# Raw Bass graph-attention layer: pre-norm, fp16 hi/lo projection, factored softmax weights and grouped row sums over hand-placed semaphores

A Trainium2 kernel in raw Bass, reviewed for correctness before it was run.

## The reference

~~~python
import numpy as np
import jax
import jax.numpy as jnp
def _softmax(x, axis=-1):
    return jax.nn.softmax(x, axis=axis)
def _gelu(x):
    return jax.nn.gelu(x, approximate=True)
def _silu(x):
    return jax.nn.silu(x)
def _sigmoid(x):
    return jax.nn.sigmoid(x)
def _layernorm(x, axis=-1, eps=1e-05):
    m = jnp.mean(x, axis=axis, keepdims=True)
    v = jnp.var(x, axis=axis, keepdims=True)
    return (x - m) / jnp.sqrt(v + eps)
def _scatter_add(tgt, idx, src, axis=0):
    return tgt.at[idx].add(src)
def _segment_sum(src, seg, n):
    return jax.ops.segment_sum(src, seg, n)
kernel_name = 'mk_adj_preln_d1_adj_r2_539ac5'
def setup_inputs(seed: int=0):
    np.random.seed(seed)
    _w = jnp.asarray
    def _rec_inputs():
        import jax
        import jax.numpy as jnp
        _gk = jax.random.key(seed)
        x = -0.0002928 + 1 * jax.random.normal(jax.random.fold_in(_gk, 1), (4096, 256), jnp.float32)
        _a = jax.random.bernoulli(jax.random.fold_in(_gk, 2), 0.00390625, (4096, 4096))
        adj = _a.astype(jnp.int32)
        return (x, adj)
    x, adj = _rec_inputs()
    def _L0_gnn_setup():
        import jax, jax.numpy as jnp
        import numpy as np
        N = 4096
        IN_F = 256
        OUT_F = 256
        ALPHA = 0.2
        NEG_INF = -9000000000000000.0
        key = jax.random.key(seed)
        k1, k2, k3, k4, k5 = jax.random.split(key, 5)
        x = jax.random.normal(k1, (N, IN_F), dtype=jnp.float32)
        adj = jax.random.randint(k2, (N, N), 0, 2, dtype=jnp.int32)
        W = jax.random.normal(k3, (OUT_F, IN_F), dtype=jnp.float32) / np.sqrt(IN_F)
        a1 = jax.random.normal(k4, (OUT_F,), dtype=jnp.float32) / np.sqrt(2 * OUT_F)
        a2 = jax.random.normal(k5, (OUT_F,), dtype=jnp.float32) / np.sqrt(2 * OUT_F)
        return {'x': x, 'adj': adj, 'W': W, 'a1': a1, 'a2': a2}
    _L0_gnn_all = _L0_gnn_setup()
    _L0_gnn_in = {k: v for k, v in _L0_gnn_all.items() if k in ('W', 'a1', 'a2')}
    del _L0_gnn_all
    return {'x': x, 'adj': adj, 'L0_gnn_W': _L0_gnn_in['W'], 'L0_gnn_a1': _L0_gnn_in['a1'], 'L0_gnn_a2': _L0_gnn_in['a2']}
def reference(x, adj, L0_gnn_W, L0_gnn_a1, L0_gnn_a2):
    import jax
    import jax.numpy as jnp
    def _L0_gnn_ref(x, adj, W, a1, a2):
        import jax, jax.numpy as jnp
        import numpy as np
        N = 4096
        IN_F = 256
        OUT_F = 256
        ALPHA = 0.2
        NEG_INF = -9000000000000000.0
        h = x @ W.T
        src = h @ a1
        dst = h @ a2
        e = jax.nn.leaky_relu(src[:, None] + dst[None, :], negative_slope=ALPHA)
        e = jnp.where(adj == 0, jnp.float32(NEG_INF), e)
        attention = jax.nn.softmax(e, axis=1)
        h_prime = attention @ h
        return h_prime
    h = jnp.maximum(_layernorm(x, axis=-1), 0.0)
    x = x + _L0_gnn_ref(h, adj, L0_gnn_W, L0_gnn_a1, L0_gnn_a2)
    return x
_drawn_inputs = setup_inputs
def setup_inputs(seed=0):
    import zlib
    import numpy as np
    out = dict(_drawn_inputs(seed))
    spreads = {}
    factors = {'L0_gnn_a1': 4.192}
    for name, (base, spread) in spreads.items():
        noise = np.random.default_rng([zlib.crc32(name.encode()), seed]).standard_normal(out[name].shape)
        drawn = base * np.exp(spread * noise) if base else spread * noise
        out[name] = jnp.asarray(drawn.astype(out[name].dtype))
    for name, factor in factors.items():
        out[name] = (out[name] * factor).astype(out[name].dtype)
    return out
~~~

## The kernel

A first version; none has passed the check yet.

The kernel computes x + GAT(relu(layernorm(x))) on one core with explicit semaphores. It factors exp(leaky_relu(s_i + d_j)) into b_j · max(c_i, g_j), so each edge weight costs one vector instruction that also applies the adjacency mask. Every large matmul runs on fp16 hi/lo pairs to keep near-fp32 accuracy. Output rows go in one group of 4 blocks and four groups of 7 blocks, each block owning a PSUM bank, while adjacency tiles stream through eight slots.

~~~python
import concourse.bass as bass
from concourse import mybir
from contextlib import ExitStack
def gat_layer(nc, x, adj_t, w, w_t, a1, a2, out):
    fp32, fp16, u32 = mybir.dt.float32, mybir.dt.float16, mybir.dt.uint32
    ALU, ACT, AX = mybir.AluOpType, mybir.ActivationFunctionType, mybir.AxisListType
    P = 128
    N, F = x.shape
    T = N // P
    KC = F // P
    FW = F + 2
    FD = F + 1
    EPS = 1e-5
    RB0 = 4
    RB = 7
    NG = (T - RB0) // RB
    assert RB0 + NG * RB == T
    W0, WG = RB0 * P, RB * P
    U = 8
    Q = T // U
    R = 4
    XB = 4
    CW = 512
    CB = CW // P
    HN_UP = 2.0 ** 11
    W_UP = 2.0 ** 15
    P_UP = 2.0 ** 15
    V_DOWN = 2.0 ** -15
    B_UP = 2.0 ** 14
    DEN_OVER_NUM = B_UP * V_DOWN / (HN_UP * W_UP * V_DOWN * V_DOWN)
    ctx = ExitStack()
    with ctx:
        def sb(name, shape, dt=fp32):
            return ctx.enter_context(nc.sbuf_tensor(name, shape, dt))
        def sem(name):
            return ctx.enter_context(nc.semaphore(name))
        x_sb = sb("x_sb", [P, T, F])
        h_sb = sb("h_sb", [P, T, FW])
        v_sb = sb("v_sb", [P, T, 2, F + 2], fp16)
        c_row = sb("c_row", [P, N])
        c_row0 = sb("c_row0", [P, W0])
        adj_sb = sb("adj_sb", [P, U, WG], u32)
        p_sb = sb("p_sb", [P, R, WG])
        p_hi = sb("p_hi", [P, R, WG], fp16)
        p_lo = sb("p_lo", [P, R, WG], fp16)
        out_sb = sb("out_sb", [P, RB, F])
        ident = sb("ident", [P, P])
        ones = sb("ones", [P, P])
        w_nat = sb("w_nat", [P, KC, F])
        w_f = sb("w_f", [P, KC, FW])
        w_hi = sb("w_hi", [P, KC, FW], fp16)
        w_lo = sb("w_lo", [P, KC, FW], fp16)
        a_sb = sb("a_sb", [P, KC, 2])
        squares = sb("squares", [P, KC, F])
        sumsq = sb("sumsq", [P, 2])
        norms = sb("norms", [P, 2])
        inv_norms = sb("inv_norms", [P, 2])
        w_scale = sb("w_scale", [P, 2])
        sd_scale = sb("sd_scale", [P, 1])
        den_scale = sb("den_scale", [P, 1])
        stats = sb("stats", [P, 2, nc.vector.BN_STATS_DIM])
        moments = sb("moments", [P, T, 2])
        eps_sb = sb("eps_sb", [P, 1])
        std = sb("std", [P, T])
        rstd = sb("rstd", [P, T])
        hn_sb = sb("hn_sb", [P, R, F])
        hnt_hi = sb("hnt_hi", [P, R, F], fp16)
        hnt_lo = sb("hnt_lo", [P, R, F], fp16)
        d_part = sb("d_part", [P, 1])
        d_one = sb("d_one", [1, 1])
        d_max = sb("d_max", [P, 1])
        t_col = sb("t_col", [P, T])
        dd_col = sb("dd_col", [P, T])
        c_col = sb("c_col", [P, T])
        g_col = sb("g_col", [P, T])
        b_col = sb("b_col", [P, T])
        bq_col = sb("bq_col", [P, T])
        diag = sb("diag", [P, CB, P])
        den = sb("den", [P, T])
        inv_den = sb("inv_den", [P, T])
        ps = ctx.enter_context(nc.psum_tensor("ps", [P, 8, 512], fp32))
        bank_w, bank_d, bank_c0 = 0, 1, 2
        bank_t, bank_h, bank_c = 4, 6, 4
        x_loaded = [sem(f"x_loaded{m}") for m in range(T // XB)]
        w_loaded = sem("w_loaded")
        adj_loaded = [sem(f"adj_loaded{u}") for u in range(U)]
        consts_ready = sem("consts_ready")
        dve_step = sem("dve_step")
        wa_done = sem("wa_done")
        sumsq_ready = sem("sumsq_ready")
        sumsq_summed = sem("sumsq_summed")
        norms_ready = sem("norms_ready")
        w_split = sem("w_split")
        moments_ready = sem("moments_ready")
        std_ready = sem("std_ready")
        hn_ready = sem("hn_ready")
        hn_turned = sem("hn_turned")
        hnt_hi_ready = sem("hnt_hi_ready")
        hnt_lo_ready = sem("hnt_lo_ready")
        h_done = sem("h_done")
        h_kept = sem("h_kept")
        d_part_ready = sem("d_part_ready")
        d_turned = sem("d_turned")
        d_one_ready = sem("d_one_ready")
        d_spread = sem("d_spread")
        t_ready = sem("t_ready")
        factors_ready = sem("factors_ready")
        b_ready = sem("b_ready")
        diag_ready = sem("diag_ready")
        c_spread = sem("c_spread")
        c_kept = sem("c_kept")
        v_hi_ready = sem("v_hi_ready")
        v_lo_ready = sem("v_lo_ready")
        weights_ready = sem("weights_ready")
        p_hi_ready = sem("p_hi_ready")
        p_lo_ready = sem("p_lo_ready")
        slot_free = sem("slot_free")
        rows_done = sem("rows_done")
        bank_free = sem("bank_free")
        out_ready = sem("out_ready")
        den_ready = sem("den_ready")
        inv_den_ready = sem("inv_den_ready")
        out_stored = [sem(f"out_stored{k}") for k in range(RB)]
        x_v = x.rearrange("(t p) f -> p t f", p=P)
        w_v = w.rearrange("(c p) k -> p c k", p=P)
        w_tv = w_t.rearrange("(c p) o -> p c o", p=P)
        out_v = out.rearrange("(t p) f -> p t f", p=P)
        edges = adj_t.bitcast(u32)
        block = ctx.enter_context(nc.Block())
        @block.sync
        def _(sp):
            sp.dma_start(x_sb[:, 0:XB, :], x_v[:, 0:XB, :]).then_inc(x_loaded[0], 16)
            sp.dma_start(w_nat[:], w_v).then_inc(w_loaded, 16)
            sp.dma_start(w_f[:, :, 0:F], w_tv).then_inc(w_loaded, 16)
            for n, a in enumerate((a1, a2)):
                sp.dma_start(a_sb[:, :, n], a.rearrange("(c p) -> p c", p=P),
                             allow_slow_non_contiguous=True).then_inc(w_loaded, 16)
            for m in range(1, T // XB):
                sp.dma_start(x_sb[:, m * XB:(m + 1) * XB, :], x_v[:, m * XB:(m + 1) * XB, :])\
                  .then_inc(x_loaded[m], 16)
            for u in range(U):
                sp.dma_start(adj_sb[:, u, 0:W0], edges[u * P:(u + 1) * P, 0:W0]).then_inc(adj_loaded[u], 16)
            with sp.Fori(1, Q) as q:
                for u in range(U):
                    sp.wait_ge(weights_ready, (q - 1) * U + (u + 1))
                    sp.dma_start(adj_sb[:, u, 0:W0], edges[bass.ds((q * U + u) * P, P), 0:W0])\
                      .then_inc(adj_loaded[u], 16)
            with sp.Fori(0, NG) as g:
                with sp.Fori(0, Q) as q:
                    for u in range(U):
                        sp.wait_ge(weights_ready, g * T + q * U + (T - U + u + 1))
                        sp.dma_start(adj_sb[:, u, :],
                                     edges[bass.ds((q * U + u) * P, P), bass.ds(g * WG + W0, WG)])\
                          .then_inc(adj_loaded[u], 16)
        @block.gpsimd
        def _(pool):
            nc.gpsimd.memset(ones[:], 1.0).then_inc(consts_ready, 1)
            nc.gpsimd.memset(eps_sb[:], EPS / HN_UP ** 2).then_inc(consts_ready, 1)
            pool.wait_ge(consts_ready, 2)
            nc.gpsimd.affine_select(out=ident[:], in_=ones[:], compare_op=ALU.is_equal, fill=0.0,
                                    base=0, pattern=[[-1, P]], channel_multiplier=1).then_inc(consts_ready, 1)
            for k in range(RB0):
                pool.wait_ge(out_ready, k + 1)
                pool.dma_start(out_v[:, k, :], out_sb[:, k, :]).then_inc(out_stored[k], 16)
            with pool.Fori(0, NG) as g:
                for k in range(RB):
                    pool.wait_ge(out_ready, g * RB + (RB0 + k + 1))
                    pool.dma_start(out_v[:, bass.ds(g * RB + (RB0 + k), 1), :], out_sb[:, k:k + 1, :])\
                        .then_inc(out_stored[k], 16)
            for k in range(RB):
                pool.wait_ge(out_stored[k], 16 * (NG + (k < RB0)))
        @block.scalar
        def _(act):
            act.wait_ge(sumsq_summed, 1)
            nc.scalar.activation(norms[:], ps[:, bank_w, 8:10], ACT.Sqrt).then_inc(norms_ready, 1)
            def std_of(m):
                act.wait_ge(moments_ready, (m + 1) * XB)
                nc.scalar.activation(std[:, m * XB:(m + 1) * XB], moments[:, m * XB:(m + 1) * XB, 1], ACT.Sqrt,
                                     bias=eps_sb[:, 0:1], scale=HN_UP ** -2).then_inc(std_ready, 1)
            def keep_h(t):
                act.wait_ge(h_done, t + 1)
                nc.scalar.activation(h_sb[:, t, :], ps[:, bank_h + t % 2, 0:FW], ACT.Copy).then_inc(h_kept, 1)
            act.wait_ge(consts_ready, 2)
            std_of(0)
            std_of(1)
            for t in range(T):
                act.wait_ge(hn_turned, t + 1)
                if t >= R:
                    act.wait_ge(h_done, t - R + 1)
                nc.scalar.activation(hnt_hi[:, t % R, :], ps[:, bank_t + t % 2, 0:F], ACT.Relu).then_inc(hnt_hi_ready, 1)
                if t >= 1:
                    keep_h(t - 1)
                if t % XB == XB - 1 and t // XB + 2 < T // XB:
                    std_of(t // XB + 2)
            keep_h(T - 1)
            act.wait_ge(t_ready, 1)
            nc.scalar.activation(c_col[:], t_col[:], ACT.Exp, scale=-0.8).then_inc(factors_ready, 1)
            act.wait_ge(t_ready, 2)
            nc.scalar.activation(g_col[:], dd_col[:], ACT.Exp, scale=0.8).then_inc(factors_ready, 1)
            nc.scalar.activation(b_col[:], dd_col[:], ACT.Exp, scale=0.2).then_inc(factors_ready, 1)
            act.wait_ge(c_spread, 1)
            nc.scalar.activation(c_row0[:], ps[:, bank_c0, :], ACT.Copy).then_inc(c_kept, 1)
            def split_hi(u, n, width):
                act.wait_ge(weights_ready, n + (u + 1))
                act.wait_ge(slot_free, n + (u + 1))
                nc.scalar.activation(p_hi[:, u % R, 0:width], p_sb[:, u % R, 0:width], ACT.Copy, scale=P_UP)\
                    .then_inc(p_hi_ready, 1)
            act.wait_ge(b_ready, 1)
            with act.Fori(0, Q) as q:
                for u in range(U):
                    t = q * U + u
                    nc.scalar.activation(v_sb[:, bass.ds(t, 1), 0, 0:F], h_sb[:, bass.ds(t, 1), 0:F], ACT.Copy,
                                         scale=bq_col[:, bass.ds(t, 1)]).then_inc(v_hi_ready, 1)
                    split_hi(u, q * U, W0)
                    if u % 4 == 2:
                        chunk = q * 2 + u // 4
                        act.wait_ge(c_spread, chunk + 2)
                        nc.scalar.activation(c_row[:, bass.ds(chunk * CW, CW)], ps[:, bank_c, :], ACT.Copy)\
                            .then_inc(c_kept, 1)
            with act.Fori(0, NG) as g:
                with act.Fori(0, Q) as q:
                    for u in range(U):
                        split_hi(u, g * T + q * U + T, WG)
        @block.vector
        def _(dve):
            steps = [0]
            def link(instruction):
                steps[0] += 1
                instruction.then_inc(dve_step, 1)
                dve.wait_ge(dve_step, steps[0])
            def moments_of(t):
                if t % XB == 0:
                    dve.wait_ge(x_loaded[t // XB], 16)
                link(nc.vector.bn_stats(stats[:, t % 2, :], x_sb[:, t, :]))
                nc.vector.bn_aggr(moments[:, t, :], stats[:, t % 2, :]).then_inc(moments_ready, 1)
            def rstd_of(m):
                dve.wait_ge(std_ready, m + 1)
                link(nc.vector.reciprocal(rstd[:, m * XB:(m + 1) * XB], std[:, m * XB:(m + 1) * XB]))
            def split_hn_lo(t):
                dve.wait_ge(hnt_hi_ready, t + 1)
                nc.vector.scalar_tensor_tensor(out=hnt_lo[:, t % R, :], in0=ps[:, bank_t + t % 2, 0:F], scalar=0.0,
                                               in1=hnt_hi[:, t % R, :], op0=ALU.max, op1=ALU.subtract)\
                    .then_inc(hnt_lo_ready, 1)
            for t in range(2 * XB):
                moments_of(t)
            dve.wait_ge(w_loaded, 64)
            dve.wait_ge(wa_done, 1)
            nc.vector.tensor_tensor_reduce(out=squares[:], in0=w_f[:, :, 0:F], in1=w_f[:, :, 0:F], scale=1.0, scalar=0.0,
                                           op0=ALU.mult, op1=ALU.add, accum_out=sumsq[:, 0:1])
            link(nc.vector.tensor_copy(w_f[:, :, F:FW], ps[:, bank_w, 0:2 * KC].rearrange("p (c n) -> p c n", c=KC)))
            nc.vector.tensor_tensor_reduce(out=squares[:, :, 0:2], in0=w_f[:, :, F:FW], in1=w_f[:, :, F:FW], scale=1.0,
                                           scalar=0.0, op0=ALU.mult, op1=ALU.add,
                                           accum_out=sumsq[:, 1:2]).then_inc(sumsq_ready, 1)
            dve.wait_ge(norms_ready, 1)
            link(nc.vector.tensor_scalar(norms[:], norms[:], 1e-15, None, ALU.max))
            link(nc.vector.reciprocal(inv_norms[:], norms[:]))
            link(nc.vector.tensor_scalar(w_scale[:], inv_norms[:], W_UP, None, ALU.mult))
            nc.vector.tensor_scalar(sd_scale[:], norms[:, 1:2], 1.0 / (HN_UP * W_UP), None, ALU.mult)
            link(nc.vector.tensor_scalar(den_scale[:], inv_norms[:, 0:1], 1.0 / 8.0, None, ALU.mult))
            for n, (a, b) in enumerate(((0, F), (F, FW))):
                link(nc.vector.tensor_scalar(w_hi[:, :, a:b], w_f[:, :, a:b], w_scale[:, n:n + 1], None, ALU.mult))
                last = nc.vector.scalar_tensor_tensor(out=w_lo[:, :, a:b], in0=w_f[:, :, a:b], scalar=w_scale[:, n:n + 1],
                                                      in1=w_hi[:, :, a:b], op0=ALU.mult, op1=ALU.subtract)
            last.then_inc(w_split, 1)
            rstd_of(0)
            for t in range(T):
                if t >= R:
                    dve.wait_ge(hn_turned, t - R + 1)
                nc.vector.tensor_scalar(hn_sb[:, t % R, :], x_sb[:, t, :], moments[:, t, 0:1], rstd[:, t:t + 1],
                                        ALU.subtract, ALU.mult).then_inc(hn_ready, 1)
                if t + 2 * XB < T:
                    moments_of(t + 2 * XB)
                if t >= 1:
                    split_hn_lo(t - 1)
                if t % XB == XB - 1 and t + 1 < T:
                    rstd_of(t // XB + 1)
            split_hn_lo(T - 1)
            dve.wait_ge(h_kept, T)
            link(nc.vector.tensor_reduce(d_part[:], h_sb[:, :, F + 1], AX.X, ALU.max))
            nc.vector.tensor_scalar(d_part[:], d_part[:], sd_scale[:, 0:1], None, ALU.mult).then_inc(d_part_ready, 1)
            dve.wait_ge(d_turned, 1)
            nc.vector.tensor_reduce(d_one[:], ps[0:1, bank_d, 0:P], AX.X, ALU.max).then_inc(d_one_ready, 1)
            nc.vector.tensor_scalar(t_col[:], h_sb[:, :, F], sd_scale[:, 0:1], None, ALU.mult)
            nc.vector.tensor_scalar(dd_col[:], h_sb[:, :, F + 1], sd_scale[:, 0:1], None, ALU.mult)
            dve.wait_ge(d_spread, 1)
            link(nc.vector.tensor_copy(d_max[:], ps[:, bank_d, P:P + 1]))
            nc.vector.tensor_scalar(t_col[:], t_col[:], d_max[:, 0:1], 0.0, ALU.add, ALU.max).then_inc(t_ready, 1)
            nc.vector.tensor_scalar(dd_col[:], dd_col[:], d_max[:, 0:1], None, ALU.subtract).then_inc(t_ready, 1)
            def diagonals(tiles):
                nc.vector.tensor_tensor(diag[:], ident[:, :].unsqueeze(1).to_broadcast([P, CB, P]),
                                        c_col[:, tiles].unsqueeze(2).to_broadcast([P, CB, P]), ALU.mult)\
                    .then_inc(diag_ready, 1)
            dve.wait_ge(factors_ready, 1)
            dve.wait_ge(consts_ready, 3)
            diagonals(slice(0, CB))
            dve.wait_ge(factors_ready, 3)
            nc.vector.tensor_scalar(bq_col[:], b_col[:], V_DOWN, None, ALU.mult).then_inc(b_ready, 1)
            link(nc.vector.tensor_scalar(v_sb[:, :, 0, F], b_col[:], B_UP, None, ALU.mult))
            link(nc.vector.scalar_tensor_tensor(out=v_sb[:, :, 1, F], in0=b_col[:], scalar=B_UP, in1=v_sb[:, :, 0, F],
                                                op0=ALU.mult, op1=ALU.subtract))
            def edge_weights(u, t, loads, c, width):
                dve.wait_ge(adj_loaded[u], loads)
                nc.vector.scalar_tensor_tensor(out=p_sb[:, u % R, 0:width], in0=c, scalar=g_col[:, bass.ds(t, 1)],
                                               in1=adj_sb[:, u, 0:width], op0=ALU.max, op1=ALU.min)\
                    .then_inc(weights_ready, 1)
            def split_lo(u, n, width):
                dve.wait_ge(p_hi_ready, n + (u + 1))
                nc.vector.scalar_tensor_tensor(out=p_lo[:, u % R, 0:width], in0=p_sb[:, u % R, 0:width], scalar=P_UP,
                                               in1=p_hi[:, u % R, 0:width], op0=ALU.mult, op1=ALU.subtract)\
                    .then_inc(p_lo_ready, 1)
            def values_lo(t):
                dve.wait_ge(v_hi_ready, t + 1)
                nc.vector.scalar_tensor_tensor(out=v_sb[:, bass.ds(t, 1), 1, 0:F], in0=h_sb[:, bass.ds(t, 1), 0:F],
                                               scalar=bq_col[:, bass.ds(t, 1)], in1=v_sb[:, bass.ds(t, 1), 0, 0:F],
                                               op0=ALU.mult, op1=ALU.subtract).then_inc(v_lo_ready, 1)
            def tiles_group0(q, first):
                for u in range(U):
                    edge_weights(u, q * U + u, (q + 1) * 16, c_row0[:], W0)
                    values_lo(q * U + u)
                    if u > 0 or not first:
                        split_lo(u - 1, q * U, W0)
                    if u % 4 == 0:
                        chunk = q * 2 + u // 4
                        dve.wait_ge(c_kept, chunk + 1)
                        diagonals(bass.ds(chunk * CB, CB))
            def tiles(g, q, first):
                for u in range(U):
                    edge_weights(u, q * U + u, g * (16 * Q) + (q + 1) * 16 + 16 * Q,
                                 c_row[:, bass.ds(g * WG + W0, WG)], WG)
                    if u > 0 or not first:
                        split_lo(u - 1, g * T + q * U + T, WG)
            def rows_out(k, b, done, stored, banks):
                if stored is not None:
                    dve.wait_ge(out_stored[k], stored)
                dve.wait_ge(rows_done, done)
                nc.vector.tensor_scalar(den[:, bass.ds(b, 1)], ps[:, k, F:FD], den_scale[:, 0:1], None, ALU.mult)\
                    .then_inc(den_ready, 1)
                dve.wait_ge(den_ready, done)
                nc.vector.reciprocal(inv_den[:, bass.ds(b, 1)], den[:, bass.ds(b, 1)]).then_inc(inv_den_ready, 1)
                dve.wait_ge(inv_den_ready, done)
                nc.vector.scalar_tensor_tensor(out=out_sb[:, k:k + 1, :], in0=ps[:, k:k + 1, 0:F],
                                               scalar=inv_den[:, bass.ds(b, 1)], in1=x_sb[:, bass.ds(b, 1), :],
                                               op0=ALU.mult, op1=ALU.add).then_inc(out_ready, 1)
                dve.wait_ge(out_ready, done)
                dve.sem_inc(bank_free, banks)
            dve.wait_ge(c_kept, 1)
            tiles_group0(0, True)
            with dve.Fori(1, Q) as q:
                tiles_group0(q, False)
            split_lo(U - 1, T - U, W0)
            for k in range(RB0):
                rows_out(k, k, k + 1, None, 1 if k < RB0 - 1 else RB - RB0 + 1)
            dve.wait_ge(c_kept, 2 * Q + 1)
            with dve.Fori(0, NG) as g:
                tiles(g, 0, True)
                with dve.Fori(1, Q) as q:
                    tiles(g, q, False)
                split_lo(U - 1, g * T + (2 * T - U), WG)
                for k in range(RB):
                    rows_out(k, g * RB + (RB0 + k), g * RB + (RB0 + k + 1), g * 16 + 16 * (k < RB0), 1)
        @block.tensor
        def _(pe):
            pe.sem_inc(slot_free, R)
            pe.wait_ge(w_loaded, 64)
            for c in range(KC):
                for o in range(KC):
                    last = nc.tensor.matmul(ps[:, bank_w, 2 * c:2 * c + 2], w_nat[:, o, c * P:(c + 1) * P], a_sb[:, o, :],
                                            start=(o == 0), stop=(o == KC - 1))
            last.then_inc(wa_done, 1)
            pe.wait_ge(consts_ready, 1)
            pe.wait_ge(sumsq_ready, 1)
            nc.tensor.matmul(ps[:, bank_w, 8:10], ones[:], sumsq[:], start=True, stop=True).then_inc(sumsq_summed, 1)
            def turn(t):
                pe.wait_ge(hn_ready, t + 1)
                if t >= 2:
                    pe.wait_ge(hnt_lo_ready, t - 1)
                for c in range(KC):
                    last = nc.tensor.transpose(ps[:, bank_t + t % 2, c * P:(c + 1) * P],
                                               hn_sb[:, t % R, c * P:(c + 1) * P], ident[:])
                last.then_inc(hn_turned, 1)
            def project(t):
                pe.wait_ge(hnt_hi_ready, t + 1)
                if t >= 2:
                    pe.wait_ge(h_kept, t - 1)
                o = ps[:, bank_h + t % 2, 0:FW]
                for c in range(KC):
                    a = hnt_hi[:, t % R, c * P:(c + 1) * P]
                    nc.tensor.matmul(o, a, w_hi[:, c, :], start=(c == 0), stop=False)
                    nc.tensor.matmul(o, a, w_lo[:, c, :], start=False, stop=False)
                pe.wait_ge(hnt_lo_ready, t + 1)
                for c in range(KC):
                    last = nc.tensor.matmul(o, hnt_lo[:, t % R, c * P:(c + 1) * P], w_hi[:, c, :],
                                            start=False, stop=(c == KC - 1))
                last.then_inc(h_done, 1)
            pe.wait_ge(consts_ready, 3)
            pe.wait_ge(w_split, 1)
            turn(0)
            for t in range(T):
                if t + 1 < T:
                    turn(t + 1)
                project(t)
            pe.wait_ge(d_part_ready, 1)
            nc.tensor.transpose(ps[0:1, bank_d, 0:P], d_part[:], ident[:]).then_inc(d_turned, 1)
            pe.wait_ge(d_one_ready, 1)
            nc.tensor.matmul(ps[:, bank_d, P:P + 1], ones[0:1, :], d_one[:], start=True, stop=True).then_inc(d_spread, 1)
            def spread_c(bank, chunks):
                pe.wait_ge(diag_ready, chunks)
                nc.tensor.matmul(ps[:, bank, :], ones[:], diag[:], start=True, stop=True).then_inc(c_spread, 1)
            spread_c(bank_c0, 1)
            def sums(u, t, n, blocks, first, last, freed, done):
                pe.wait_ge(p_hi_ready, n + (u + 1))
                for k in range(blocks):
                    a = p_hi[:, u % R, k * P:(k + 1) * P]
                    if first and freed is not None:
                        pe.wait_ge(bank_free, freed + (k + 1))
                    for part in range(2):
                        nc.tensor.matmul(ps[:, k, 0:FD], a, v_sb[:, bass.ds(t, 1), part, 0:FD],
                                         start=first and part == 0, stop=False, skip_group_check=True)
                pe.wait_ge(p_lo_ready, n + (u + 1))
                for k in range(blocks):
                    m = nc.tensor.matmul(ps[:, k, 0:FD], p_lo[:, u % R, k * P:(k + 1) * P],
                                         v_sb[:, bass.ds(t, 1), 0, 0:FD], start=False, stop=last, skip_group_check=True)
                    if last:
                        m.then_inc(rows_done, 1)
                    elif k == blocks - 1:
                        m.then_inc(slot_free, 1)
                if last:
                    pe.wait_ge(rows_done, done)
                    pe.sem_inc(slot_free, 1)
            def tiles_group0(q, first, last):
                for u in range(U):
                    if u % 4 == 1:
                        spread_c(bank_c, q * 2 + (u // 4 + 2))
                    pe.wait_ge(v_lo_ready, q * U + (u + 1))
                    sums(u, q * U + u, q * U, RB0, first and u == 0, last and u == U - 1, None, RB0)
            def tiles(g, q, first, last):
                for u in range(U):
                    sums(u, q * U + u, g * T + q * U + T, RB, first and u == 0, last and u == U - 1,
                         g * RB, g * RB + (RB0 + RB))
            tiles_group0(0, True, False)
            with pe.Fori(1, Q - 1) as q:
                tiles_group0(q, False, False)
            tiles_group0(Q - 1, False, True)
            pe.wait_ge(c_kept, 2 * Q + 1)
            with pe.Fori(0, NG) as g:
                tiles(g, 0, True, False)
                with pe.Fori(1, Q - 1) as q:
                    tiles(g, q, False, False)
                tiles(g, Q - 1, False, True)
def kernel(x, adj, L0_gnn_W, L0_gnn_a1, L0_gnn_a2):
    import numpy as np
    import concourse.bacc as bacc
    from concourse.bass_utils import run_bass_kernel_spmd as run
    w = np.asarray(L0_gnn_W)
    arrays = {
        "x": np.ascontiguousarray(x),
        "adj_t": np.ascontiguousarray(np.asarray(adj).T),
        "w": np.ascontiguousarray(w),
        "w_t": np.ascontiguousarray(w.T),
        "a1": np.ascontiguousarray(L0_gnn_a1),
        "a2": np.ascontiguousarray(L0_gnn_a2),
    }
    nc = bacc.Bacc("TRN2", target_bir_lowering=False, num_devices=1)
    args = [nc.dram_tensor(name, a.shape, mybir.dt.from_np(a.dtype), kind="ExternalInput").ap()
            for name, a in arrays.items()]
    out = nc.dram_tensor("out", arrays["x"].shape, mybir.dt.float32, kind="ExternalOutput").ap()
    gat_layer(nc, *args, out)
    return run(nc, [arrays], core_ids=[0]).results[0]["out"]
~~~

## The check

The check is the build for the chip, then a run in the instruction-level simulator with its race detector on. The run must end, and the outputs must be finite and agree with the reference within bounds. The ways it can end:

A. it passes
B. a data race: two accesses to the same memory (SBUF, PSUM or DRAM) that nothing orders, a PSUM bank conflict among them
C. a semaphore race: a wait that different increments can meet, or an increment or clear that is not ordered with a wait and can change what the wait sees
D. deadlock or hang: instructions wait on each other for ever, whether the build finds the cycle, the simulator stops, or the run times out
E. NaN or inf turns up in an output or on the way
F. wrong values: finite, but they differ from the reference by more than the check allows
G. a read of memory that was never written or still holds another tile's data, or an access out of bounds
H. the build refuses the kernel: no space, an operand or instruction that the hardware rules do not allow, or a check of the builder such as low-precision accumulation
I. the chip stops the program with an error

## The review, before the run

**Algebra.** Dividing by exp(s_i+dmax) gives b_j·max(g_j, c_i). Clamping t at 0 handles rows whose scores are all negative. Both factors are at most 1, so `op0=ALU.max, op1=ALU.min` against adjacency 0/1 masks correctly. `adj_t` is [j, i], which matches `p_sb` as lhsT. The scales cancel: num/den = h·2^11/(norm·2^14), and `den_scale` = inv_norm/8 undoes it. The fp16 peaks are 2^15 for p, 2^14 for b, at most 2^15 for v, and under 2^15 for the normalised input, so nothing overflows. A row without edges would give 0·inf, but with about 16 neighbours expected its chance is about 5e-4 over all rows.

**Space.** The SBUF tensors sum to about 203,000 bytes per partition. The Trainium skill's SBUF page gives about 208 KiB (212,992 bytes) usable, so they fit. `ps` takes all eight PSUM banks.

**Projection phase.**
- `turn(t)` waits `hnt_lo_ready >= t-1`, so both readers of its transpose bank are finished.
- `project(t)` waits `h_kept >= t-1`.
- `hnt_hi` reuse waits `h_done >= t-R+1`, which also covers the DVE read because PE waited for `hnt_lo_ready`.
- `stats` has two slots, and the link on the next `bn_stats` orders the earlier `bn_aggr`.
- ACT issues `std_of(m)` four tiles before DVE needs it, so no cycle forms.

**Ring of four.** `p_sb` deserves the most care, because `edge_weights(n)` has no direct wait on its slot. Before it, `split_lo(n-2)` waits `p_hi_ready >= n-1`. ACT reached that only after `weights_ready >= n-1`, so edge(n-2) is complete, and with it the earlier `split_lo(n-4)`. ACT's read of tile n-4 is covered too. At a group boundary the trailing `split_lo(U - 1, ...)` supplies the same chain. `p_hi` and `p_lo` reuse goes through `slot_free`: 4 initially plus one per tile. The last tile's increment follows `pe.wait_ge(rows_done, done)`, so it is ordered with the matmul increments.

**Counts.**
- `adj_loaded[u]` reaches 16·4 in group 0, then `g*64 + (q+1)*16 + 64`. The loader's `T-U+u+1` names the last reader of slot u.
- `diag_ready` and `c_spread` end at 9. `c_kept` ends at 1+8 = 9 = `2*Q + 1`.
- `bank_free` after group 0 is 3+4 = 7, then 7 per group, matching `g*RB + k + 1`.
- `out_stored[k]` ends at 5 stores for k<4 and 4 otherwise, as the final waits ask.

**c-row pipeline.** DVE builds the diagonal at u=0 and 4, PE spreads it at u=1 and 5, and ACT copies it at u=2 and 6. ACT at tile n needs PE past tile n-2. That needs `split_lo(n-2)`, which DVE reaches on `v_hi(n-1)`, already issued. There is no deadlock.

**Banks.** `bank_c0` = 2 is reused by group 0 only after `v_lo_ready`, which follows ACT's copy. `bank_c` = 4 joins the sums only after `c_kept >= 9`. During `rows_out`, DVE reads bank k while PE works in later banks. `start=first and part == 0` opens each bank once per group. Three accumulation groups share `bank_w`, but they run one after the other.

**Overlaps.** ACT writes `v_sb[..., 0, 0:F]` while DVE writes column F. The two DMAs into `a_sb` interleave. Both pairs are disjoint by element. Column F+1 of `v_sb` is never read.

**DVE hazards.** Dependent setup steps go through `link` or a cross-engine chain. `rows_out` waits on each of its own results.

**Residual doubt.** Some operand forms cannot be settled by reading: register-indexed pointer scalars such as `g_col[:, bass.ds(t, 1)]`, uint32 mixed with fp32 in one vector instruction, and 3-D `rhs` against a 2-D matmul output. The least trusted place is that set of builder rules, followed by the implicit `p_sb` ordering.

Chances: A 0.63, B 0.08, C 0.04, D 0.04, E 0.02, F 0.05, G 0.02, H 0.11, I 0.01.

Forecast: A

## The result

The version passed the check.

## Why

No earlier try and no run with a part left out is shown. The pass shows that the whole version holds in the simulator on the inputs used. The reasons below are read from the code, and the slips described are not run.

**`p_sb` without a direct slot wait.** `edge_weights` for tile n overwrites the slot of tile n-4. Before it, DVE runs `split_lo` for tile n-2, which waits `dve.wait_ge(p_hi_ready, n + (u + 1))`. ACT works in order, so its read of tile n-4 is finished. ACT also waited on `weights_ready` for tile n-2, and DVE's `split_lo` for tile n-4 stands before that edge write. At a `q` boundary `split_lo(-1, ...)` uses slot `-1 % R` = 3, and tile 7 also sits in slot 3. Had the call been skipped there, `p_lo_ready` would fall one short at each such boundary, PE would read `p_lo` slots on the wrong counts, and it would stop by the end of the group.

**Slot accounting.** PE starts with `pe.sem_inc(slot_free, R)` and adds one per tile. The last tile of a group adds its one after `pe.wait_ge(rows_done, done)`. Without that increment each group would lose one credit. After four groups `slot_free` would be 4 + 4·31 = 128, while ACT's first tile of the last group waits for 129, so the kernel would hang.

**Adjacency slots.** The reload in the main loop waits `g * T + q * U + (T - U + u + 1)`, which is the tile eight places earlier, the last reader of slot `u`. DVE's thresholds rise by 16 per load, and each reload starts only after the preceding load has been consumed. One load therefore cannot fill another's count.

**Bank reuse.** `bank_free` is raised by `dve.sem_inc(bank_free, banks)` after DVE waits for its own `out_ready`. Group 0 raises it to 3 + 4 = 7. The larger step also opens banks 4 to 6, which group 0 never used for sums. With a step of 1 the count would stop at 4, and PE would wait for 5 forever. `bank_c` = 4 is also protected by `pe.wait_ge(c_kept, 2 * Q + 1)`, a count of 9 that needs all the ACT copies.

**PSUM accumulation.** The Trainium skill's PSUM page says a first-matmul flag clears written-bits over the whole bank in the quadrants it writes. Each sum block has its own bank, and `start=first and part == 0` fires once per bank in each group, so no group clears another's bits.

**Numbers.** Both softmax factors are at most 1, so `ALU.max` then `ALU.min` against 0 or 1 gives the masked weight, and `P_UP` takes it to at most 2^15. A normalised row has length at most 16·2^11 = 2^15. The weights are divided by their Frobenius norm and multiplied by 2^15, so `h_sb` is at most about 2^30, and `V_DOWN` returns it to 2^15, within fp16. The numerator carries 2^26/norm and the denominator 2^29, which `1.0 / 8.0` and `inv_norms` cancel.

**Operand forms.** The build accepted the register-indexed scalars, and the uint32 mask operand gave correct results.

The evidence does not settle how close the error came to the bound, whether every wait is needed, or how other inputs behave. A row without edges would multiply zero by the reciprocal of zero.

## On a chip

The ScalarE skill page reports errors of tens to hundreds of units in the last place for Sqrt and Exp and advises measuring. The pass leaves open same-engine timing on VectorE: the `p_sb` argument takes the increment of a later VectorE instruction as proof that an earlier one has finished. No chip run is shown.

## The review in hindsight

The forecast was right. The deciding step was the `p_sb` trace: the review saw that `edge_weights(n)` "has no direct wait on its slot" and then found the order in `split_lo(n-2)`, ACT's in-order work and `weights_ready`. The second was counting semaphores through the groups: 7 for `bank_free` after group 0, a final 9 for `c_kept` and `diag_ready`, and five or four stores per output slot.

It kept its chief remaining doubt on operand forms, which reading could not close and the build and the run did.

One real gap: it did not discuss `pe.wait_ge(consts_ready, 1)`, a wait below the total on a semaphore that three GpSimd instructions raise. That wait means "the ones are written" only because the `ones` memset is issued first on the same engine. The forecast gave the semaphore-race case 0.04 without closing that line; the check reported nothing there.

## What to carry to other kernels

Where a ring slot is overwritten without its own wait, walk back from the write through the earlier waits on the same engine and ask which earlier tile they prove finished for each engine that reads the slot, including across loop and group boundaries. Count credits over all groups, not one: a loss of one per group may hang only in the last. When a wait threshold is below a semaphore's total, check that the increments can land in one order alone; for DMAs, issue from one engine does not give that, since two in flight on one semaphore can fill each other's count.
